# A change to a kernel

A Trainium2 kernel in Tile for eight cores. Each change is traced through the code before it is run; then its result is given, and at the end why.

## The inputs

From the reference program:

~~~python
kernel_name = 'mk_xattn_ffn_d1_seqx_r2_be86ed'
~~~

The reference program's inputs, by name, type and shape, before any split over the cores:

~~~text
x: bfloat16 [2, 2048, 512]
ctx_1024: bfloat16 [2, 77, 512]
mask_Bx1x1xS2_ff1: bfloat16 [2, 1, 1, 77]
L0_xattn_wq: bfloat16 [512, 512]
L0_xattn_bq: bfloat16 [512]
L0_xattn_wk: bfloat16 [512, 512]
L0_xattn_bk: bfloat16 [512]
L0_xattn_wv: bfloat16 [512, 512]
L0_xattn_bv: bfloat16 [512]
L0_xattn_wo: bfloat16 [512, 512]
L0_xattn_bo: bfloat16 [512]
L0_ffn_w_q: bfloat16 [512, 2048]
L0_ffn_bn_gamma: bfloat16 [2048]
L0_ffn_bn_beta: bfloat16 [2048]
L0_ffn_keys: bfloat16 [8, 128, 2, 128]
L0_ffn_down_embed: bfloat16 [16384, 512]
L0_ffn_up_embed: bfloat16 [16384, 512]
~~~

## The kernel

This version passes the check below.

~~~python
import concourse.bass as bass
import concourse.tile as tile
from concourse import mybir
F32 = mybir.dt.float32
F32R = mybir.dt.float32r
BF = mybir.dt.bfloat16
U16 = mybir.dt.uint16
U32 = mybir.dt.uint32
ALU = mybir.AluOpType
ACT = mybir.ActivationFunctionType
AX = mybir.AxisListType
GROUPS = [list(range(8))]
def input_shard_spec():
    return {
        "x": ("core_a", ("core_b", "hbm"), None),
        "ctx_1024": ("core_a", None, None),
        "mask_Bx1x1xS2_ff1": ("core_a", None, None, None),
    }
def kernel(tc, ins, outs):
    nc = tc.nc
    x_d = ins["x"][0]
    ctx_d = ins["ctx_1024"][0]
    mask_d = ins["mask_Bx1x1xS2_ff1"]
    wd_d, wu_d = ins["L0_ffn_down_embed"], ins["L0_ffn_up_embed"]
    out = outs[0]
    NT, H, S2 = 4, 16, 77
    ND = 288
    HSLOT, HSP = 24, 8
    from contextlib import ExitStack
    with ExitStack() as st:
        cp = st.enter_context(tc.sbuf_pool(name="const", bufs=1))
        wk = st.enter_context(tc.sbuf_pool(name="work", bufs=2))
        ps = st.enter_context(tc.psum_pool(name="ps", bufs=1))
        big = st.enter_context(tc.sbuf_pool(name="big", bufs=1))
        class At:
            def __init__(self, start, end):
                self.o, self.end = start, end
            def tile(self, shape, dt, name, **kw):
                n = 1
                for v in shape[1:]:
                    n *= v
                n = -(-n * {BF: 2, U16: 2}.get(dt, 4) // 32) * 32
                t = big.tile(shape, dt, name=name, tag=name, offset=self.o)
                self.o += n
                assert self.o <= self.end, (name, self.o, self.end)
                return t
        GEND = 128 * ND * 2
        SOFF = GEND + HSLOT * 4 * ND * 2
        XOFF = SOFF + 3 * 4096
        HEND = XOFF
        ap = At(65536, 65536 + 28672)
        sa = At(SOFF, HEND)
        def over(shape, dt, name, offset):
            return big.tile(shape, dt, name=name, tag=name, offset=offset)
        QOFF, KOFF = 32768, 65536 + 28672
        cnt = [0, 0]
        def psA(shape, dt=F32):
            cnt[0] += 1
            if cnt[0] % 5 < 3:
                return ps.tile(shape, dt, name="psA", tag="psA", bufs=3)
            return ps.tile(shape, dt, name="psG", tag="psG", bufs=2)
        def psB(shape, dt=F32):
            return ps.tile(shape, dt, name="psB", tag="psB", bufs=2)
        nc.scalar.preload_act_table_set("natural_log_exp_and_others")
        x_sb = over([128, NT, 512], BF, "x_sb", XOFF)
        xv = x_d.rearrange("(j p) d -> p j d", p=128)
        nc.sync.dma_start(out=x_sb[:, 0:2, :], in_=xv[:, 0:2, :])
        ctx_sb = ap.tile([S2, 512], BF, name="ctx_sb")
        nc.scalar.dma_start(out=ctx_sb[:], in_=ctx_d)
        nc.sync.dma_start(out=x_sb[:, 2:4, :], in_=xv[:, 2:4, :])
        early = ExitStack()
        ep = early.enter_context(tc.sbuf_pool(name="early", bufs=1))
        dn_own = ep.tile([128, 16, 512], BF, name="dn_own")
        dT_own = over([128, 16, 4, 128], BF, "dT_own", KOFF + 16384)
        wqf = over([128, 4, 2048], F32R, "wqf", 0)
        W = {}
        rzo = ap.o
        for n in ("wk", "wq", "wv", "wo"):
            W[n] = ap.tile([128, 4, 512], BF, name=n)
        def loadw(n, e):
            e.dma_start(out=W[n][:], in_=ins["L0_xattn_" + n].rearrange("(k p) e -> p k e", p=128))
        loadw("wk", nc.scalar)
        loadw("wq", nc.sync)
        pid = nc.sync.partition_id()
        for i in range(4):
            nc.sync.dma_start(out=dn_own[:, 4 * i:4 * i + 4, :], in_=wd_d[bass.ds(pid * 2048 + 512 * i, 512), :].rearrange("(i p) d -> p i d", p=128))
        loadw("wv", nc.sync)
        loadw("wo", nc.sync)
        rows = ap.tile([40, 128], BF, name="rows")
        nc.gpsimd.dma_start(out=rows[32:36, :], in_=ins["L0_xattn_bq"].rearrange("(e p) -> e p", p=128))
        nc.gpsimd.dma_start(out=rows[36:40, :], in_=ins["L0_xattn_bk"].rearrange("(e p) -> e p", p=128))
        nc.gpsimd.dma_start(out=rows[0:16, :], in_=ins["L0_ffn_bn_gamma"].rearrange("(e p) -> e p", p=128))
        nc.gpsimd.dma_start(out=rows[16:32, :], in_=ins["L0_ffn_bn_beta"].rearrange("(e p) -> e p", p=128))
        brow = ap.tile([1, 2, 512], BF, name="brow")
        mrep = ap.tile([128, S2], BF, name="mrep")
        nc.scalar.dma_start(out=mrep[:], in_=mask_d[0, 0, 0, :].partition_broadcast(128))
        mcol = ap.tile([S2, 1], BF, name="mcol")
        with nc.allow_non_contiguous_dma("mask column"):
            nc.scalar.dma_start(out=mcol[:], in_=mask_d[0, 0, 0, :].unsqueeze(1))
        nc.scalar.dma_start(out=brow[:, 0, :], in_=ins["L0_xattn_bv"][None, :])
        nc.scalar.dma_start(out=brow[:, 1, :], in_=ins["L0_xattn_bo"][None, :])
        wqb = over([128, 4, 2048], BF, "wqb", QOFF)
        wq_v = ins["L0_ffn_w_q"].rearrange("(k p) e -> p k e", p=128)
        for k in range(4):
            nc.sync.dma_start(out=wqb[:, k, :], in_=wq_v[:, k, :])
        keys_sb = ep.tile([128, 8, 256], BF, name="keys_sb")
        nc.sync.dma_start(out=keys_sb[:], in_=ins["L0_ffn_keys"].rearrange("h k p d -> k h (p d)"))
        ident = cp.tile([128, 128], BF, name="ident")
        nc.gpsimd.memset(ident[:], 1.0)
        nc.gpsimd.affine_select(out=ident[:], in_=ident[:], pattern=[[-1, 128]], compare_op=ALU.is_equal, fill=0.0, base=0, channel_multiplier=1)
        ones = cp.tile([128, 128], BF, name="ones")
        nc.vector.memset(ones[:], 1.0)
        epst = cp.tile([128, 1], F32, name="epst")
        nc.vector.memset(epst[:], 1e-5)
        iota8 = cp.tile([128, 8, 8], BF, name="iota8")
        nc.gpsimd.iota(iota8[:], pattern=[[1, 8], [0, 8]], base=0, channel_multiplier=0, allow_small_or_imprecise_dtypes=True)
        nm = ap.tile([128, NT, 128], BF, name="nm")
        nc.gpsimd.memset(nm[:], 0.0)
        identf = cp.tile([128, 128], F32, name="identf")
        nc.gpsimd.tensor_copy(identf[:], ident[:])
        selc = ap.tile([128, 4], F32, name="selc")
        nc.vector.tensor_reduce(selc[:], ident[:].rearrange("p (q g) -> p g q", g=32)[:, 0:4, :], axis=AX.X, op=ALU.add)
        sel = ap.tile([128, 4, S2], BF, name="sel")
        nc.vector.tensor_copy(sel[:], selc[:].unsqueeze(2).to_broadcast([128, 4, S2]))
        ENG = mybir.EngineType
        ms = ExitStack()
        ms.enter_context(tc.manual_schedule(engines={ENG.PE, ENG.DVE, ENG.Activation}))
        def ln_stats(mv, j, xin):
            st6 = wk.tile([128, 6], F32, name="st6", bufs=4)
            nc.vector.bn_stats(st6[:], xin)
            nc.vector.bn_aggr(mv[:, j, :], st6[:])
        def ln_rstd(rs, mv):
            nc.scalar.activation(rs, mv, ACT.Ln, bias=epst[:])
            nc.scalar.activation(rs, rs, ACT.Exp, scale=-0.5)
        def psX(hf, shape, dt=F32):
            if hf:
                return ps.tile(shape, dt, name="psG", tag="psG", bufs=2)
            return ps.tile(shape, dt, name="psA", tag="psA", bufs=3)
        SC = 32.0 ** -0.5
        colT = cp.tile([128, 40], F32, name="colT")
        mv1 = ap.tile([128, NT, 2], F32, name="mv1")
        rs1 = ap.tile([128, NT], F32, name="rs1")
        xnT = sa.tile([128, 4, 512], BF, name="xnT")
        qT = ep.tile([128, 4, 512], BF, name="qT")
        mb = ap.tile([128, S2], BF, name="mb")
        mcb = ap.tile([S2, 1], BF, name="mcb")
        mcf = ap.tile([S2, 1], F32, name="mcf")
        ctxT = ap.tile([128, 4, S2], BF, name="ctxT")
        kT = ap.tile([128, 4, S2], BF, name="kT")
        v_sb = ap.tile([S2, 512], BF, name="v_sb")
        nmT = ap.tile([128, 512], BF, name="nmT")
        aT = over([S2, 2, 4, 4, 256], BF, "aT", QOFF + 16384)
        cT = sa.tile([128, 4, 512], BF, name="cT")
        x1 = cp.tile([128, NT, 512], BF, name="x1")
        x2g = cp.tile([128, 4, 512], BF, name="x2g")
        x2T = ep.tile([128, 4, 512], F32R, name="x2T")
        x2Tb = cp.tile([128, 4, ND], BF, name="x2Tb")
        mv2 = cp.tile([128, NT, 2], F32, name="mv2")
        rs2 = cp.tile([128, NT], F32, name="rs2")
        xns = {}
        def xn(j):
            xns[j] = sa.tile([128, 512], BF, name="xn%d" % j)
            nc.vector.tensor_scalar(xns[j][:], x_sb[:, j, :], mv1[:, j, 0:1], rs1[:, j:j + 1], ALU.subtract, ALU.mult)
        def xnt(j, copy):
            pt = psB([128, 4, 128], BF)
            for k in range(4):
                nc.tensor.transpose(pt[:, k, :], xns[j][:, k * 128:(k + 1) * 128], ident[:])
            copy(xnT[:, :, j * 128:(j + 1) * 128], pt[:])
        def qhalf(hf, mm, dve):
            cs = slice(256 * hf, 256 * hf + 256)
            pq = psX(hf, [128, 2, 256])
            for m in range(2):
                for k in range(4):
                    nc.tensor.matmul(pq[:, m, :], W["wq"][:, k, (2 * mm + m) * 128:(2 * mm + m + 1) * 128], xnT[:, k, cs], start=(k == 0), stop=(k == 3))
            for m in range(2):
                c = 32 + 2 * mm + m
                if m and dve:
                    nc.vector.tensor_scalar(qT[:, 2 * mm + m, cs], pq[:, m, :], SC, colT[:, c:c + 1], ALU.mult, ALU.add)
                else:
                    nc.scalar.activation(qT[:, 2 * mm + m, cs], pq[:, m, :], ACT.Identity, scale=SC, bias=colT[:, c:c + 1])
        def rowmax(j, q):
            pq = psX(j // 2, [128, 4, S2])
            r = slice(32 * q, 32 * q + 32)
            nc.tensor.matmul(pq[:], ones[32 * q:32 * q + 1, :], mb[32 * q:32 * q + 1, :].unsqueeze(1).to_broadcast([1, 4, S2]), start=True, stop=False)
            for g in range(4):
                nc.tensor.matmul(pq[:, g, :], qT[r, g, j * 128:(j + 1) * 128], kT[r, g, :], start=False, stop=(g == 3))
            nc.vector.tensor_reduce(nm[:, j, 32 * q:32 * q + 4], pq[:], axis=AX.X, op=ALU.max, negate=True)
        def nmt(j):
            pt = psB([128, 128], BF)
            nc.tensor.transpose(pt[:], nm[:, j, :], ident[:])
            nc.scalar.copy(nmT[:, j * 128:(j + 1) * 128], pt[:])
        def exps(hf, gp_, q):
            cs = slice(256 * hf, 256 * hf + 256)
            r = slice(32 * q, 32 * q + 32)
            pq = psX(hf, [S2, 2, 256])
            for g in range(2):
                nc.tensor.matmul(pq[:, g, :], kT[r, 2 * gp_ + g, :], qT[r, 2 * gp_ + g, cs], start=True, stop=False)
                nc.tensor.matmul(pq[:, g, :], sel[r, 2 * gp_ + g, :], nmT[r, cs], start=False, stop=True)
            nc.scalar.activation(aT[:, hf, q, 2 * gp_:2 * gp_ + 2, :], pq[:], ACT.Exp, bias=mcf[:])
        def context(hf, gp_):
            cs = slice(256 * hf, 256 * hf + 256)
            pz, pc = psB([128, 2, 256]), psB([128, 2, 256])
            for q in range(4):
                nc.tensor.matmul(pz[32 * q:32 * q + 32, :, :], ones[:S2, :32], aT[:, hf, q, 2 * gp_:2 * gp_ + 2, :], start=True, stop=True)
            rz = over([128, 2, 256], F32, "rz%d%d" % (hf, gp_), rzo + 2048 * (2 * hf + gp_))
            nc.scalar.activation(rz[:], pz[:], ACT.Ln)
            nc.scalar.activation(rz[:], rz[:], ACT.Exp, scale=-1.0)
            for q in range(4):
                for g in range(2):
                    h = 4 * (2 * gp_ + g) + q
                    nc.tensor.matmul(pc[32 * q:32 * q + 32, g, :], v_sb[:, h * 32:h * 32 + 32], aT[:, hf, q, 2 * gp_ + g, :], start=True, stop=True)
            nc.vector.tensor_tensor(cT[:, 2 * gp_:2 * gp_ + 2, cs], pc[:], rz[:], ALU.mult)
        pos, x2fs = {}, {}
        def xres(j):
            pos[j] = psX(j // 2, [128, 512])
            nc.tensor.matmul(pos[j][:], ident[:], x_sb[:, j, :], start=True, stop=False)
            nc.tensor.matmul(pos[j][:], ones[0:1, :], brow[:, 1, :], start=False, stop=False)
        def xwo(j):
            for k in range(4):
                nc.tensor.matmul(pos[j][:], cT[:, k, j * 128:(j + 1) * 128], W["wo"][:, k, :], start=False, stop=(k == 3))
            ln_stats(mv2, j, pos[j][:])
            ln_rstd(rs2[:, j:j + 1], mv2[:, j, 1:2])
        def x2norm(j):
            x2fs[j] = over([128, 512], F32, "x2f%d" % j, rzo + 2048 * j)
            nc.vector.tensor_scalar(x2fs[j][:], pos[j][:], mv2[:, j, 0:1], rs2[:, j:j + 1], ALU.subtract, ALU.mult)
        def x2t(j, copy):
            pt = psB([128, 4, 128])
            for k in range(4):
                nc.tensor.transpose(pt[:, k, :], x2fs[j][:, k * 128:(k + 1) * 128], identf[:])
            copy(x2T[:, :, j * 128:(j + 1) * 128], pt[:])
        dT_all = nc.dram_tensor("dT_all", [4, 8, 128, 2048], BF)
        def downT(i, copy):
            pt = ps.tile([128, 2, 4, 128], BF, name="acc", tag="acc", bufs=1)
            for ii in range(2):
                for k in range(4):
                    nc.tensor.transpose(pt[:, ii, k, :], dn_own[:, 2 * i + ii, k * 128:(k + 1) * 128], ident[:])
            copy(dT_own[:, 2 * i:2 * i + 2, :, :], pt[:])
        def send_dT(cc, sem, i, n):
            c, f = i // 4, (i % 4) * 512
            cc.remote_dma_broadcast_einops(dT_all[c][:, :, f:f + 512 * n], dT_own[:, i:i + n, :, :].rearrange("p i k e -> p (i k e)"), remote_sem=sem, repeat="R p f -> S R p f")
            return lambda: cc.wait_inc(sem, 16, acquire=[dT_all[c][:, :, f:f + 512 * n]])
        def send_late(i, n):
            with tc.collective(replica_groups=GROUPS, shared_outs=[dT_all[i // 4]], sems=1, stream="dT") as cc:
                send_dT(cc, cc.sems[0], i, n)()
        keysT = over([128, 16, 128], F32R, "keysT", KOFF)
        def run(gen):
            while True:
                try:
                    next(gen)
                except StopIteration as e:
                    return e.value
        def keyst(p, hh):
            pt = psB([128, 4, 128], BF)
            for h in range(4):
                nc.tensor.transpose(pt[:, h, :], keys_sb[:, hh * 4 + h, p * 128:(p + 1) * 128], ident[:])
            nc.vector.tensor_copy(keysT[:, p * 8 + hh * 4:p * 8 + hh * 4 + 4, :], pt[:])
        V, A = nc.vector.tensor_copy, nc.scalar.copy
        def warm(n):
            pw = ps.tile([128, 4, 128], F32, name="acc", tag="acc", bufs=1)
            for _ in range(n):
                nc.tensor.matmul(pw[:], ones[:], ones[:].unsqueeze(1).to_broadcast([128, 4, 128]), start=True, stop=True)
        for j in range(4):
            ln_stats(mv1, j, x_sb[:, j, :])
            if j % 2:
                ln_rstd(rs1[:, j - 1:j + 1], mv1[:, j - 1:j + 1, 1])
        nc.vector.tensor_scalar(mb[:], mrep[:], 1.0, 1.0e9, ALU.subtract, ALU.mult)
        xn(0)
        xn(1)
        warm(17)
        pg = psB([128, 40], BF)
        nc.tensor.transpose(pg[:], rows[:], ident[:40, :40])
        pt = psB([128, 4, S2 + 1], BF)
        for k in range(4):
            nc.tensor.transpose(pt[:, k, :S2], ctx_sb[:, k * 128:(k + 1) * 128], ident[:S2, :S2])
        nc.vector.tensor_copy(colT[:], pg[:])
        nc.vector.tensor_copy(ctxT[:], pt[:, :, :S2])
        nc.vector.tensor_scalar(colT[:, 32:36], colT[:, 32:36], SC, None, ALU.mult)
        xnt(0, A)
        xnt(1, V)
        xn(2)
        xn(3)
        pk = ps.tile([128, 4, S2], F32, name="acc", tag="acc", bufs=1)
        for m in range(4):
            for k in range(4):
                nc.tensor.matmul(pk[:, m, :], W["wk"][:, k, m * 128:(m + 1) * 128], ctxT[:, k, :], start=(k == 0), stop=(k == 3))
        for m in range(4):
            nc.vector.tensor_scalar(kT[:, m, :], pk[:, m, :], colT[:, 36 + m:37 + m], None, ALU.add)
        qhalf(0, 0, True)
        qhalf(0, 1, True)
        xnt(2, A)
        xnt(3, A)
        nc.vector.tensor_scalar(mcb[:], mcol[:], 1.0, 1.0e9, ALU.subtract, ALU.mult)
        nc.vector.tensor_copy(mcf[:], mcb[:])
        pv = psB([S2, 512])
        for q in range(4):
            rowmax(0, q)
            nc.tensor.matmul(pv[:], ctxT[:, q, :], W["wv"][:, q, :], start=(q == 0), stop=False)
        nc.tensor.matmul(pv[:], ones[0:1, :S2], brow[:, 0, :], start=False, stop=True)
        nc.scalar.copy(v_sb[:], pv[:])
        qhalf(1, 0, False)
        nmt(0)
        for q in range(4):
            rowmax(1, q)
        qhalf(1, 1, False)
        nmt(1)
        with tc.collective(replica_groups=GROUPS, shared_outs=[dT_all[c] for c in range(3)], sems=6, stream="dT") as cc:
            arr = []
            def down(i, copy):
                downT(i, copy)
                if i < 6:
                    arr.append(send_dT(cc, cc.sems[i], 2 * i, 2))
            down(0, A)
            for q in range(4):
                exps(0, 0, q)
                rowmax(2, q)
            for q in range(4):
                exps(0, 1, q)
                if q == 0:
                    nmt(2)
                rowmax(3, q)
            down(1, V)
            nmt(3)
            context(0, 0)
            for q in range(4):
                exps(1, 0, q)
            context(0, 1)
            down(2, V)
            for q in range(4):
                exps(1, 1, q)
            xres(0)
            xres(1)
            down(3, V)
            xwo(0)
            xwo(1)
            down(4, V)
            context(1, 0)
            x2norm(0)
            x2norm(1)
            context(1, 1)
            down(5, V)
            x2t(0, A)
            x2t(1, V)
            for j in (0, 1):
                nc.scalar.copy(x1[:, j, :], pos[j][:])
            xres(2)
            xres(3)
            xwo(2)
            xwo(3)
            down(6, V)
            x2norm(2)
            x2norm(3)
            x2t(2, A)
            x2t(3, V)
            down(7, A)
            for i in range(4):
                keyst(i // 2, i % 2)
            for j in (2, 3):
                nc.scalar.copy(x1[:, j, :], pos[j][:])
            nc.scalar.copy(x2g[:, 0, :], x2fs[0][:])
            for v in range(3):
                nc.scalar.copy(x2g[0:96, 1 + v, :], x2fs[1][0:96, :])
            for v in range(3):
                nc.sync.dma_start(out=x2g[96:128, 1 + v, :], in_=x2g[32 * v:32 * v + 32, 1, :])
            for w in arr:
                w()
        for k in range(4):
            nc.gpsimd.tensor_copy(wqf[:, k, :], wqb[:, k, :])
        q2 = big.tile([128, 16, 512], F32R, name="q2", tag="q2", offset=QOFF)
        bnA = cp.tile([128, 16], F32, name="bnA")
        bcol = cp.tile([128, 16], F32R, name="bcol")
        halves = [list(range(4)) + list(range(8, 12)), list(range(4, 8)) + list(range(12, 16))]
        allsts = []
        def bn(hh):
            av = allsts[hh][:].rearrange("p r (e o s) -> p e r o s", o=2, s=3)
            tm = wk.tile([128, 8, 8, 2], F32, name="tm", bufs=1)
            s1 = wk.tile([128, 8], F32, name="s1")
            s2 = wk.tile([128, 8], F32, name="s2")
            s3 = wk.tile([128, 8], F32, name="s3")
            mm = wk.tile([128, 8], F32, name="mm")
            yy = wk.tile([128, 8], F32, name="yy")
            iy = wk.tile([128, 8], U32, name="iy")
            nc.vector.tensor_reduce(s1[:], av[:, :, :, :, 1], axis=AX.XY, op=ALU.add)
            yield 0.2, 0
            nc.vector.tensor_tensor(tm[:], av[:, :, :, :, 1], av[:, :, :, :, 1], ALU.mult)
            nc.vector.tensor_reduce(s3[:], av[:, :, :, :, 2], axis=AX.XY, op=ALU.add)
            nc.vector.tensor_reduce(s2[:], tm[:], axis=AX.XY, op=ALU.add)
            yield 0.5, 0
            nc.vector.tensor_scalar(s1[:], s1[:], 1.0 / 16, None, ALU.mult)
            nc.vector.scalar_tensor_tensor(s2[:], s2[:], 256.0, s3[:], ALU.mult, ALU.add)
            nc.vector.tensor_tensor(mm[:], s1[:], s1[:], ALU.mult)
            nc.vector.scalar_tensor_tensor(s2[:], s2[:], 1.0 / 4096, mm[:], ALU.mult, ALU.subtract)
            nc.vector.tensor_scalar(s2[:], s2[:], 0.0, 1e-5, ALU.max, ALU.add)
            yield 0.1, 0
            if hh == 0:
                nc.scalar.activation(yy[:], s2[:], ACT.Ln)
                nc.scalar.activation(yy[:], yy[:], ACT.Exp, scale=-0.5)
            else:
                nc.vector.tensor_scalar(iy[:], s2[:].bitcast(U32), 1, None, ALU.logical_shift_right)
                nc.vector.tensor_scalar(yy[:].bitcast(U32), iy[:], -1.0, float(0x5F3759DF), ALU.mult, ALU.add)
                for _ in range(3):
                    nc.vector.tensor_tensor(mm[:], yy[:], yy[:], ALU.mult)
                    yield 0.1, 0
                    nc.vector.scalar_tensor_tensor(mm[:], mm[:], -0.5, s2[:], ALU.mult, ALU.mult)
                    nc.vector.scalar_tensor_tensor(yy[:], mm[:], 1.5, yy[:], ALU.add, ALU.mult)
                    yield 0.2, 0
            def cols(t):
                return t.rearrange("p (a b h) -> p a b h", a=2, b=2)[:, :, hh, :]
            y2, m2 = yy[:].rearrange("p (a h) -> p a h", a=2), s1[:].rearrange("p (a h) -> p a h", a=2)
            nc.vector.tensor_tensor(cols(bnA[:]), y2, cols(colT[:, 0:16]), ALU.mult)
            nc.vector.tensor_tensor(mm[:].rearrange("p (a h) -> p a h", a=2), m2, cols(bnA[:]), ALU.mult)
            nc.vector.tensor_tensor(cols(bcol[:]), cols(colT[:, 16:32]), mm[:].rearrange("p (a h) -> p a h", a=2), ALU.subtract)
        ks = over([128, 16, 128], F32R, "ks", KOFF + 8192)
        def norm(hh):
            for i, e in enumerate(halves[hh]):
                if i % 2 and not hh:
                    nc.scalar.activation(ks[:, e, :], keysT[:, e, :], ACT.Identity, scale=bnA[:, e:e + 1])
                else:
                    nc.vector.tensor_scalar(ks[:, e, :], keysT[:, e, :], bnA[:, e:e + 1], None, ALU.mult)
        for hh in range(2):
            stats = cp.tile([128, 8, 6], F32, name="stats%d" % hh)
            allst = over([128, 8, 48], F32, "allst%d" % hh, XOFF + 1536 * hh)
            allsts.append(allst)
            for i, e in enumerate(halves[hh]):
                pq = psA([128, 512])
                for k in range(4):
                    nc.tensor.matmul(pq[:], wqf[:, k, e * 128:(e + 1) * 128], x2T[:, k, :], start=(k == 0), stop=(k == 3))
                nc.vector.bn_stats(stats[:, i, :], pq[:])
                nc.scalar.copy(q2[:, e, :], pq[:])
                if hh and i == 4:
                    run(bn(0))
                    norm(0)
                    nc.vector.tensor_copy(x2Tb[:, :, 0:256], x2T[:, :, 256:512])
                    nc.vector.tensor_copy(x2Tb[:, :, 256:288], x2T[:, :, 224:256])
            with tc.collective(replica_groups=GROUPS, shared_outs=[allst[:]], sems=1) as cc:
                (recv,) = cc.sems
                cc.remote_dma_broadcast_einops(allst[:], stats[:].rearrange("p e s -> p (e s)"), remote_sem=recv, repeat="R p f -> S p R f")
                cc.wait_inc(recv, 16, acquire=[allst[:]])
            for i in range(2):
                send_late(12 + 2 * hh + i, 1)
        idx_all = cp.tile([128, 2, 64], U32, name="idx_all")
        dups = [cp.tile([128, 3, 128 if j else 64], F32, name="dup%d" % j) for j in range(NT)]
        def sims(j, h0, nh, p):
            pq = ps.tile([128, nh, 128], F32, name="psA", tag="psA", bufs=3)
            e0 = p * 8 + h0
            for h in range(nh):
                e = e0 + h
                nc.tensor.matmul(pq[:, h, :], q2[:, e, j * 128:(j + 1) * 128], ks[:, e, :], start=True, stop=False)
                nc.tensor.matmul(pq[:, h, :], bcol[:, e:e + 1].to_broadcast([128, 128]), keysT[:, e, :], start=False, stop=True)
            return pq
        def maxes(pq, m8, i8, p, nh, off=0):
            for h in range(nh + 1):
                if h < nh:
                    nc.vector.max(m8[:, p, off + h, :], pq[:, h, :])
                if h:
                    nc.vector.max_index(i8[:, p, off + h - 1, :], m8[:, p, off + h - 1, :], pq[:, h - 1, :])
                yield (0.42 if 0 < h < nh else 0.21), 0
        def m8i8(nh):
            return wk.tile([128, 2, nh, 8], F32, name="m8"), wk.tile([128, 2, nh, 8], U16, name="i8")
        def decode(j, h0, nh, m8, i8):
            n8 = nh * 8
            sl = slice(h0 * 8, h0 * 8 + n8)
            asc = wk.tile([128, nh, 8, 8], F32, name="asc", bufs=1)
            nc.vector.tensor_tensor(asc[:], m8[:, 0].unsqueeze(3).to_broadcast([128, nh, 8, 8]),
                                    m8[:, 1].unsqueeze(2).to_broadcast([128, nh, 8, 8]), ALU.add)
            yield 0.07 * nh + 0.06, 0
            s8 = wk.tile([128, nh, 8], F32, name="s8")
            p8 = wk.tile([128, n8], U16, name="p8")
            if8 = wk.tile([128, 2 * nh, 8, 8], BF, name="if8", bufs=1)
            clock["a"] += 0.12 * nh
            nc.scalar.copy(if8[:], i8[:].rearrange("p i h k -> p (i h) k").unsqueeze(3).to_broadcast([128, 2 * nh, 8, 8]))
            av = asc[:].rearrange("p h i j -> p h (i j)")
            for h in range(nh + 1):
                if h < nh:
                    nc.vector.max(s8[:, h, :], av[:, h, :])
                if h:
                    nc.vector.max_index(p8[:, h * 8 - 8:h * 8], s8[:, h - 1, :], av[:, h - 1, :])
                yield (0.29 if 0 < h < nh else 0.15), 0
            th = wk.tile([128, nh, 8], F32, name="th")
            nc.vector.tensor_tensor(th[:], s8[:], s8[:, :, 0:1].to_broadcast([128, nh, 8]), ALU.subtract)
            nc.scalar.activation(th[:], th[:], ACT.Tanh, scale=0.5)
            pij = wk.tile([128, 2, n8], U16, name="pij")
            nc.vector.tensor_scalar(pij[:, 0, :], p8[:], 3, None, ALU.logical_shift_right)
            nc.vector.tensor_scalar(pij[:, 1, :], p8[:], 7, None, ALU.bitwise_and)
            yield 0.5, 0
            pf = wk.tile([128, 2 * nh, 8], BF, name="pf", bufs=1)
            nc.vector.tensor_copy(pf[:], pij[:].rearrange("p i (h s) -> p (i h) s", s=8))
            eq = wk.tile([128, 2 * nh, 8, 8], BF, name="eq", bufs=1)
            nc.vector.tensor_tensor(eq[:], pf[:].unsqueeze(2).to_broadcast([128, 2 * nh, 8, 8]),
                                    iota8[:].unsqueeze(1).to_broadcast([128, 2 * nh, 8, 8]), ALU.is_equal)
            yield 0.07 * nh + 0.2, 0
            nc.vector.tensor_tensor(eq[:], eq[:], if8[:], ALU.mult)
            yield 0.07 * nh + 0.08, 0
            nc.vector.tensor_tensor(eq[:, :, 0:4], eq[:, :, 0:4], eq[:, :, 4:8], ALU.add)
            yield 0.035 * nh + 0.08, 0
            nc.vector.tensor_tensor(eq[:, :, 0:2], eq[:, :, 0:2], eq[:, :, 2:4], ALU.add)
            yield 0.02 * nh + 0.08, 0
            dp = dups[j]
            nc.vector.tensor_tensor(dp[:, 0:2, sl].rearrange("p i (h s) -> p i h s", s=8),
                                    eq[:, :, 0].rearrange("p (i h) s -> p i h s", i=2), eq[:, :, 1].rearrange("p (i h) s -> p i h s", i=2), ALU.add)
            yield 0.02 * nh + 0.08, 0
            if j < 2:
                nc.vector.scalar_tensor_tensor(idx_all[:, j, sl], dp[:, 0, sl], 128.0, dp[:, 1, sl], ALU.mult, ALU.add)
            yield 0.12, 0
            return th
        def softmax(j, h0, nh, th):
            sl = slice(h0 * 8, h0 * 8 + nh * 8)
            t3 = wk.tile([128, nh, 8], F32, name="t3")
            nc.vector.tensor_scalar(t3[:], th[:], -1.0, 1.0, ALU.mult, ALU.add)
            nc.vector.reciprocal(t3[:], t3[:])
            yield 0.06 * nh + 0.2, 0
            nc.vector.scalar_tensor_tensor(th[:], th[:], 1.0, t3[:], ALU.add, ALU.mult)
            ssum = wk.tile([128, nh], F32, name="ssum")
            nc.vector.tensor_reduce(ssum[:], th[:], axis=AX.X, op=ALU.add)
            nc.vector.reciprocal(ssum[:], ssum[:])
            yield 0.4, 0
            nc.vector.tensor_tensor(dups[j][:, 2, sl].rearrange("p (h k) -> p h k", k=8), th[:], ssum[:].unsqueeze(2).to_broadcast([128, nh, 8]), ALU.mult)
            yield 0.15, 0
        def topk0(h0, nh):
            m8, i8 = m8i8(nh)
            for p in range(2):
                yield from maxes(sims(0, h0, nh, p), m8, i8, p, nh)
            return (yield from decode(0, h0, nh, m8, i8))
        clock = {"d": 0.0, "p": 0.0, "a": 0.0}
        th0 = run(topk0(0, 1))
        clock["a"] = 0.0
        ms.close()
        early.close()
        gp = st.enter_context(tc.sbuf_pool(name="gath", bufs=4))
        oh = st.enter_context(tc.sbuf_pool(name="oneh", bufs=2))
        o_sb = over([128, NT, 512], BF, "o_sb", XOFF)
        identz = cp.tile([128, 3, 128], BF, name="identz")
        nc.gpsimd.memset(identz[:], 0.0)
        for v in range(3):
            nc.gpsimd.tensor_copy(identz[0:96, v, :], ident[0:96, :])
            nc.gpsimd.tensor_copy(identz[96:128, v, 32 * v:32 * v + 32], ident[96:128, 96:128])
        idxr = cp.tile([128, 48], U32, name="idxr")
        gater = cp.tile([128, 48], F32, name="gater")
        iotaM = cp.tile([128, 128, 8], BF, name="iotaM")
        nc.gpsimd.iota(iotaM[:], pattern=[[1, 128], [0, 8]], base=0, channel_multiplier=0, allow_small_or_imprecise_dtypes=True)
        GA = over([128, 2, 128, 64], BF, "GA", 0)
        GC = over([128, 128, 32], BF, "GC", 65536)
        GB = []
        def gblock(b):
            if b < 2:
                return GA[:, b]
            if b == 4:
                return GC[:]
            if not GB:
                GB.append(over([128, 2, 128, 64], BF, "GB", 32768))
            return GB[0][:, b - 2]
        GS = 8
        NG = 14
        acc = {}
        def group(g):
            if g < 8:
                return g * GS, idx_all[:, 0, :], dups[0][:, 2, :], x2g[:, 0, :], 0, g == 0, g == 7, ident[:]
            v = (g - 8) // 2
            return (g - 8) * GS, idxr[:], gater[:], x2g[:, 1 + v, :], 1, g == 8, g == 13, identz[:, v, :]
        gds, gus, hvs, avs, dgs = {}, {}, {}, {}, {}
        def gather(n):
            up, i = n
            s0, idx = group(i // 8)[:2]
            if not up:
                t = gp.tile([128, 512], BF, name="gd", bufs=8)
                src = wd_d
                gds[i] = t
            else:
                t = gp.tile([128, 512], BF, name="gu", bufs=7)
                src = wu_d
                gus[i] = t
            c = s0 + i % 8
            nc.gpsimd.indirect_dma_start(out=t[:], out_offset=None, in_=src[:, :], in_offset=bass.IndirectOffsetOnAxis(ap=idx[:, c:c + 1], axis=0))
        scrs = {}
        def dot(n):
            g, k = n // 8, n % 8
            if k == 0:
                hvs[g] = wk.tile([128, GS], F32, name="hv")
            scr = gp.tile([128, 512], BF, name="scr", bufs=4)
            scrs[n] = scr
            nc.vector.tensor_tensor(scr[:], gds.pop(n)[:], group(g)[3], ALU.mult)
        def dsum(n):
            g, k = n // 8, n % 8
            scr = scrs.pop(n)
            nc.scalar.activation(scr[:], scr[:], ACT.Identity, accum_out=hvs[g][:, k:k + 1])
        def dot1(n):
            g, k = n // 8, n % 8
            if k == 0:
                hvs[g] = wk.tile([128, GS], F32, name="hv")
            scr = gp.tile([128, 512], BF, name="scr", bufs=4)
            nc.vector.scalar_tensor_tensor(scr[:], gds.pop(n)[:], 1.0, group(g)[3], ALU.mult, ALU.mult, accum_out=hvs[g][:, k:k + 1])
        def act_g(g):
            avs[g] = wk.tile([128, GS], F32, name="av_")
            nc.scalar.activation(avs[g][:], hvs[g][:], ACT.Gelu_apprx_tanh)
        def av_g(g):
            s0, _, gates = group(g)[:3]
            nc.vector.tensor_tensor(avs[g][:], avs[g][:], gates[:, s0:s0 + GS], ALU.mult)
        def diag(g, k):
            dg = gp.tile([128, 128], BF, name="dg", bufs=5)
            if gate_done[0] or clock["a"] < clock["d"]:
                clock["a"] += 0.3
                nc.scalar.activation(dg[:], group(g)[7], ACT.Identity, scale=avs[g][:, k:k + 1])
            else:
                nc.vector.tensor_scalar(dg[:], group(g)[7], avs[g][:, k:k + 1], None, ALU.mult)
                clock["d"] += 0.16
            dgs[g, k] = dg
        def mm_up(g, k):
            _, _, _, _, a, first, last, _ = group(g)
            if first and k == 0:
                acc[a] = ps.tile([128, 512], F32, name="acc", tag="acc", bufs=1)
            nc.tensor.matmul(acc[a][:], dgs.pop((g, k))[:], gus.pop(8 * g + k)[:], start=(first and k == 0), stop=(last and k == 7))
            if last and k == 7:
                n = 96 if a else 128
                nc.vector.tensor_tensor(o_sb[:n, a, :], acc[a][:n], x1[:n, a, :], ALU.add)
        odr = nc.dram_tensor("odr", [8, 128, 512], BF)
        def out_view(j, a):
            return out[a].rearrange("(r j p) d -> j r p d", j=NT, p=128)[j]
        def send0():
            dst = odr[:, :, :]
            with tc.collective(replica_groups=GROUPS, shared_outs=[dst], sems=1, stream="out") as cc:
                cc.remote_dma_broadcast_einops(dst, o_sb[:, 0, :], remote_sem=cc.sems[0], repeat="R p f -> S R p f")
                cc.wait_inc(cc.sems[0], 16, acquire=[dst])
            for a in range(2):
                nc.sync.dma_start(out=out_view(0, a), in_=dst[a * 4:a * 4 + 4])
        def send_rest(tiles):
            ev = [over([128, 8, 512], BF, "every%d" % j, 8192 * j) for j in tiles]
            with tc.collective(replica_groups=GROUPS, shared_outs=[e[:] for e in ev], sems=len(tiles), stream="out") as cc:
                for sem, e, j in zip(cc.sems, ev, tiles):
                    cc.remote_dma_broadcast_einops(e[:], o_sb[:, j, :], remote_sem=sem, repeat="R p f -> S p R f")
                for sem, e in zip(cc.sems, ev):
                    cc.wait_inc(sem, 16, acquire=[e[:]])
            for e, j in zip(ev, tiles):
                for a in range(2):
                    (nc.scalar if a else nc.sync).dma_start(out=out_view(j, a).rearrange("r p d -> p r d"), in_=e[:, a * 4:a * 4 + 4, :])
        def picksT(j):
            dp = dups[j]
            nc.vector.tensor_copy(dp[:, :, 64:128], dp[:, :, 0:64])
            pt = ps.tile([128, 3, 128], F32, name="psG", tag="psG", bufs=2)
            for i in range(3):
                nc.tensor.transpose(pt[:, i, :], dp[:, i, :], identf[:])
            yield 0.2, 0.5
            S = oh.tile([128, 3, 64], BF, name="S", bufs=3)
            yield 0, 0
            yield 0, 0
            for a in range(2):
                r = slice(64 * a, 64 * a + 64)
                if j == 1:
                    nc.vector.tensor_copy(S[r, :, :16], pt[r, :, 96 + 16 * a:112 + 16 * a])
                else:
                    nc.vector.tensor_copy(S[r, :, :].rearrange("p i (u t) -> p i u t", t=32),
                                          pt[r, :, :].rearrange("p i (u a t) -> p i u a t", a=2, t=32)[:, :, :, a, :])
            yield 0.5, 0
            if j == 1:
                return [(S, 0, 4, 16)]
            return [(S, 32 * u, 2 * j - 4 + u, 32) for u in range(2)]
        def onehots(S, p0):
            U = oh.tile([128, 128, 8], BF, name="U", bufs=3)
            V = oh.tile([128, 128, 8], BF, name="V", bufs=3)
            bc = [S[:, i, p0:p0 + 8].unsqueeze(1).to_broadcast([128, 128, 8]) for i in range(3)]
            nc.vector.tensor_tensor(V[:], iotaM[:], bc[1], ALU.is_equal)
            yield 0.63, 0
            nc.vector.tensor_tensor(U[:], iotaM[:], bc[0], ALU.is_equal)
            yield 0.63, 0
            nc.vector.tensor_tensor(V[:], V[:], bc[2], ALU.mult)
            yield 0.63, 0
            return U, V
        def gmm(UV, q, b, t, hn):
            U, V = UV
            tag = "psA" if q else "psG"
            pgs = [ps.tile([128, 4, 128], F32, name=tag, tag=tag, bufs=3 if q else 2) for a in range(2)]
            for p in range(4):
                for a in range(2):
                    r = slice(64 * a, 64 * a + 64)
                    nc.tensor.matmul(pgs[a][:, p, :], V[r, :, 4 * q + p], U[r, :, 4 * q + p], start=True, stop=True)
            for a in range(2):
                ta = t + a * hn + 4 * q
                clock["a"] += 0.48
                nc.scalar.copy(gblock(b)[:, :, ta:ta + 4].rearrange("p x t -> p t x"), pgs[a][:])
        def gates(jobs):
            pend = None
            for S, o, b, hn in jobs:
                for p0 in range(0, hn, 8):
                    UV = yield from onehots(S, o + p0)
                    if pend:
                        for q in range(2):
                            gmm(pend[0], q, *pend[1:])
                            yield 0, 0.45
                    pend = (UV, b, p0, hn)
            for q in range(2):
                gmm(pend[0], q, *pend[1:])
                yield 0, 0.45
        def dve_led():
            late = [softmax(0, 0, 1, th0)]
            def weave(gen):
                n = 0
                while True:
                    try:
                        v = next(gen)
                    except StopIteration as e:
                        return e.value
                    yield v
                    n += 1
                    if n > 3 and late:
                        w = next(late[0], None)
                        if w is None:
                            late.pop(0)
                        else:
                            yield w
            m8, i8 = m8i8(3)
            pqs = [sims(0, 1, 3, p) for p in range(2)]
            def bn1():
                yield from bn(1)
                norm(1)
                yield 1.8, 0
            late.append(bn1())
            for p in range(2):
                yield from weave(maxes(pqs[p], m8, i8, p, 3))
            th = yield from weave(decode(0, 1, 3, m8, i8))
            while late:
                yield from late.pop(0)
            late.append(softmax(0, 1, 3, th))
            halfs = [(0, 4, p) for p in range(2)] + [(j, h0, p) for j in (2, 1, 3) for p in range(2) for h0 in (0, 4)]
            j, h0, p = halfs[0]
            nxt = sims(j, h0, 4, p)
            yield 0, 0.5
            Ss = []
            def finish(j, h0, nh, th):
                yield from softmax(j, h0, nh, th)
                if j == 1:
                    ix, gt = idx_all[:, 1, :], dups[1][:, 2, :]
                    for v in range(3):
                        c, t = slice(16 * v, 16 * v + 16), slice(32 * v, 32 * v + 32)
                        nc.sync.dma_start(out=idxr[96:128, c], in_=ix[t, 48:64])
                        nc.sync.dma_start(out=gater[96:128, c], in_=gt[t, 48:64])
                    nc.vector.tensor_copy(idxr[0:96, :], ix[0:96, 0:48])
                    nc.vector.tensor_copy(gater[0:96, :], gt[0:96, 0:48])
                    yield 0.2, 0
                if j:
                    us = yield from picksT(j)
                    if j < 3:
                        late.append(gates(us))
                    else:
                        Ss.extend(us)
            for i, (j, h0, p) in enumerate(halfs):
                pq = nxt
                if i + 1 < len(halfs):
                    j1, h1, p1 = halfs[i + 1]
                    nxt = sims(j1, h1, 4, p1)
                    if i + 2 == len(halfs):
                        sims_done[0] = True
                nh = 8 if j else 4
                if p == 0 and (h0 == 0 or j == 0):
                    m8, i8 = m8i8(nh)
                yield 0, 0.5
                yield from weave(maxes(pq, m8, i8, p, 4, h0 if j else 0))
                if p == 1 and h0 == 4:
                    h = 0 if j else 4
                    th = yield from weave(decode(j, h, nh, m8, i8))
                    late.append(finish(j, h, nh, th))
            while late:
                g = late.pop(0)
                v = next(g, None)
                if v is not None:
                    late.append(g)
                    yield v
            yield from gates(Ss)
        chunks = [(c, r) for c in range(4) for r in range(8)]
        Hc = {}
        Hd = nc.dram_tensor("Hd", [HSP, 128, 4 * ND], BF)
        gate_done, sims_done = [False], [False]
        ns = [0]
        def stream(name):
            ns[0] += 1
            return over([128, 4, 512], BF, "%s%d" % (name, ns[0]), SOFF + 4096 * (ns[0] % 3))
        def hidden(i):
            c, r = chunks[i]
            dT = stream("dT")
            nc.sync.dma_start(out=dT[:].rearrange("p i e -> p (i e)"), in_=dT_all[c, r])
            sp = 14 <= i < 14 + HSP
            slot = 6 + i % 2 if 14 <= i < 24 else i if i < 6 else i + 10 if i < 14 else i - 16
            h = over([128, 4, ND], BF, "H%d" % i, GEND + slot * 4 * ND * 2)
            for il in range(4):
                ph = psB([128, ND])
                for k in range(4):
                    nc.tensor.matmul(ph[:], dT[:, il, k * 128:(k + 1) * 128], x2Tb[:, k, :], start=(k == 0), stop=(k == 3))
                nc.scalar.activation(h[:, il, :], ph[:], ACT.Gelu_apprx_tanh)
                clock["a"] += 0.33
                yield 0.75 if i < 16 else 0.55
            if sp:
                nc.sync.dma_start(out=Hd[i - 14], in_=h[:].rearrange("p i t -> p (i t)"))
            else:
                Hc[i] = h
        def reload(i):
            Hc[14 + i] = over([128, 4, ND], BF, "R%d" % i, GEND + (i if i < 6 else i + 10) * 4 * ND * 2)
            nc.sync.dma_start(out=Hc[14 + i][:].rearrange("p i t -> p (i t)"), in_=Hd[i])
        accs = []
        def upload(i):
            c, r = chunks[i]
            up = stream("up")
            ix0 = r * 16 + c * 4
            nc.sync.dma_start(out=up[:], in_=wu_d[ix0 * 128:(ix0 + 4) * 128, :].rearrange("(i p) d -> p i d", p=128))
            return up
        def gated(i):
            c, r = chunks[i]
            ix0 = r * 16 + c * 4
            h = Hc[i]
            for Gx, t0 in ((GA, 0), (GB[0], 128)):
                hv = h[:, :, t0:t0 + 128].rearrange("p i (b t) -> p i b t", t=64)
                nc.vector.tensor_tensor(hv, hv, Gx[:, :, ix0:ix0 + 4, :].rearrange("p b i t -> p i b t"), ALU.mult)
            nc.vector.tensor_tensor(h[:, :, 256:], h[:, :, 256:], GC[:, ix0:ix0 + 4, :], ALU.mult)
        def pe_led():
            for i in range(32):
                while i >= 24 and not sims_done[0]:
                    yield None
                yield from hidden(i)
            while not gate_done[0]:
                yield None
            accs.extend(ps.tile([128, ND], F32, name="psA", tag="psA", bufs=3) for m in range(3))
            accs.append(ps.tile([128, ND], F32, name="psG", tag="psG", bufs=2))
            order = list(range(14)) + list(range(14 + HSP, 32)) + list(range(14, 14 + HSP))
            gated(order[0])
            for n, i in enumerate(order):
                if n + 1 < 32:
                    gated(order[n + 1])
                up = upload(i)
                for il in range(4):
                    for m in range(4):
                        nc.tensor.matmul(accs[m][:], up[:, il, m * 128:(m + 1) * 128], Hc[i][:, il, :], start=(n == 0 and il == 0), stop=(n == 31 and il == 3))
                    yield 0.6
                if n < HSP:
                    reload(n)
        def dense_out():
            oT = over([128, 4, ND], F32, "oT", 40960)
            for m in range(4):
                (nc.vector.tensor_copy if m % 2 else nc.scalar.copy)(oT[:, m, :], accs[m][:])
            for j, t0, r0 in ((2, 0, 0), (3, 128, 0), (1, 160, 96)):
                pt = psB([128, 4, 128])
                for m in range(4):
                    nc.tensor.transpose(pt[:, m, :], oT[:, m, t0:t0 + 128], identf[:])
                nc.vector.tensor_tensor(o_sb[r0:, j, :], pt[r0:].rearrange("p m d -> p (m d)"), x1[r0:, j, :], ALU.add)
        ENG = mybir.EngineType
        with tc.manual_schedule(engines={ENG.PE, ENG.DVE, ENG.Activation, ENG.Pool}):
            dq, pq_ = dve_led(), pe_led()
            events = {}
            t = 0.0
            def fill(t):
                while True:
                    moved = False
                    if clock["d"] < t and not gate_done[0]:
                        v = next(dq, None)
                        if v is None:
                            gate_done[0] = True
                        else:
                            clock["d"] = clock["d"] + v[0]
                            clock["p"] += v[1]
                        moved = True
                    if clock["p"] < t:
                        v = next(pq_, "end")
                        if v is None or v == "end":
                            clock["p"] = max(clock["p"], t)
                        else:
                            clock["p"] += v
                        moved = True
                    if not moved:
                        return
            def at(n, fn, *a):
                events.setdefault(n, []).append((fn, a))
            N = 8 * NG
            seq = [(0, i) for i in range(8)] + [(1, i) for i in range(7)] + [(0, i) for i in range(8, 18)]
            for i in range(7, N):
                seq += [(0, i + 11)] * (i + 11 < N) + [(1, i)]
            pos = {u: n for n, u in enumerate(seq)}
            for i in range(N):
                at(pos[0, i] + 4, dot, i)
                g, k = i // 8, i % 8
                if k == 7:
                    n = pos[0, i] + 7
                    at(n, act_g, g)
                    at(n + 3, av_g, g)
                    for kk in range(8):
                        m = max(n + 4 + 2 * kk, pos[1, 8 * g + kk] + 2)
                        at(m, diag, g, kk)
                        at(m + 2, mm_up, g, kk)
            fill(0.0)
            for n in range(len(seq) + 32):
                if n < len(seq):
                    gather(seq[n])
                elif n == len(seq):
                    send0()
                for fn, a in events.pop(n, ()):
                    if fn is dot and (gate_done[0] or clock["a"] > clock["d"] + 0.5):
                        fn = dot1
                    elif fn is dot:
                        clock["a"] += 0.61
                        at(n + 2, dsum, *a)
                    fn(*a)
                    clock["d"] += {dot: 0.4, dot1: 0.66, av_g: 0.1}.get(fn, 0)
                    clock["p"] += {mm_up: 0.26}.get(fn, 0)
                t += 0.96
                clock["d"] = max(clock["d"], t - 3)
                clock["p"] = max(clock["p"], t - 3)
                clock["a"] = max(clock["a"], t - 3)
                fill(t)
            fill(1e9)
            dense_out()
            send_rest((2, 3, 1))
~~~

## The check

Each version is built for the chip and then run in the instruction-level simulator with its race detector on. The run must end, and the outputs must be finite and agree with the reference within bounds. A version can fail by a data race, a semaphore race, a deadlock, NaN or inf, wrong values, a read of memory that it has not written, or a refusal by the build. The simulator fills memory that was never written with NaN and refuses most reads of bytes that still belong to an earlier tile. Tile gives a tile its slot at its first write; tiles of one tag take their slots in the order in which the code first writes them, while other ready work may be reordered; a deadlock over slots is found when the kernel is built.

## Change 1, to the kernel above

~~~diff
--- before.py
+++ after.py
@@ -56,11 +56,13 @@
         cnt = [0, 0]
         def psA(shape, dt=F32):
             cnt[0] += 1
-            if cnt[0] % 5 < 3:
-                return ps.tile(shape, dt, name="psA", tag="psA", bufs=3)
+            if cnt[0] % 7 in (0, 2, 5):
+                return ps.tile(shape, dt, name="psB", tag="psB", bufs=3)
+            if cnt[0] % 7 in (1, 4):
+                return ps.tile(shape, dt, name="psA", tag="psA", bufs=2)
             return ps.tile(shape, dt, name="psG", tag="psG", bufs=2)
         def psB(shape, dt=F32):
-            return ps.tile(shape, dt, name="psB", tag="psB", bufs=2)
+            return ps.tile(shape, dt, name="psB", tag="psB", bufs=3)
         nc.scalar.preload_act_table_set("natural_log_exp_and_others")
         x_sb = over([128, NT, 512], BF, "x_sb", XOFF)
         xv = x_d.rearrange("(j p) d -> p j d", p=128)
@@ -135,7 +137,7 @@
         def psX(hf, shape, dt=F32):
             if hf:
                 return ps.tile(shape, dt, name="psG", tag="psG", bufs=2)
-            return ps.tile(shape, dt, name="psA", tag="psA", bufs=3)
+            return ps.tile(shape, dt, name="psA", tag="psA", bufs=2)
         SC = 32.0 ** -0.5
         colT = cp.tile([128, 40], F32, name="colT")
         mv1 = ap.tile([128, NT, 2], F32, name="mv1")
@@ -418,6 +420,9 @@
                     nc.vector.tensor_scalar(ks[:, e, :], keysT[:, e, :], bnA[:, e:e + 1], None, ALU.mult)
         for hh in range(2):
             stats = cp.tile([128, 8, 6], F32, name="stats%d" % hh)
+            if not hh:
+                nc.vector.tensor_copy(x2Tb[:, :, 0:256], x2T[:, :, 256:512])
+                nc.vector.tensor_copy(x2Tb[:, :, 256:288], x2T[:, :, 224:256])
             allst = over([128, 8, 48], F32, "allst%d" % hh, XOFF + 1536 * hh)
             allsts.append(allst)
             for i, e in enumerate(halves[hh]):
@@ -429,8 +434,7 @@
                 if hh and i == 4:
                     run(bn(0))
                     norm(0)
-                    nc.vector.tensor_copy(x2Tb[:, :, 0:256], x2T[:, :, 256:512])
-                    nc.vector.tensor_copy(x2Tb[:, :, 256:288], x2T[:, :, 224:256])
+                    nc.scalar.preload_act_table_set("gelu_apprx_tanh_and_others")
             with tc.collective(replica_groups=GROUPS, shared_outs=[allst[:]], sems=1) as cc:
                 (recv,) = cc.sems
                 cc.remote_dma_broadcast_einops(allst[:], stats[:].rearrange("p e s -> p (e s)"), remote_sem=recv, repeat="R p f -> S p R f")
@@ -440,7 +444,7 @@
         idx_all = cp.tile([128, 2, 64], U32, name="idx_all")
         dups = [cp.tile([128, 3, 128 if j else 64], F32, name="dup%d" % j) for j in range(NT)]
         def sims(j, h0, nh, p):
-            pq = ps.tile([128, nh, 128], F32, name="psA", tag="psA", bufs=3)
+            pq = ps.tile([128, nh, 128], F32, name="psA", tag="psA", bufs=2)
             e0 = p * 8 + h0
             for h in range(nh):
                 e = e0 + h
@@ -666,7 +670,7 @@
         def gmm(UV, q, b, t, hn):
             U, V = UV
             tag = "psA" if q else "psG"
-            pgs = [ps.tile([128, 4, 128], F32, name=tag, tag=tag, bufs=3 if q else 2) for a in range(2)]
+            pgs = [ps.tile([128, 4, 128], F32, name=tag, tag=tag, bufs=2) for a in range(2)]
             for p in range(4):
                 for a in range(2):
                     r = slice(64 * a, 64 * a + 64)
@@ -814,8 +818,7 @@
                 yield from hidden(i)
             while not gate_done[0]:
                 yield None
-            accs.extend(ps.tile([128, ND], F32, name="psA", tag="psA", bufs=3) for m in range(3))
-            accs.append(ps.tile([128, ND], F32, name="psG", tag="psG", bufs=2))
+            accs.extend(ps.tile([128, ND], F32, name=n, tag=n, bufs=2) for n in ("psA", "psA", "psG", "psG"))
             order = list(range(14)) + list(range(14 + HSP, 32)) + list(range(14, 14 + HSP))
             gated(order[0])
             for n, i in enumerate(order):
~~~

### Trace

1. Hunks in order.
 - H1: `psA()` rotates over `cnt % 7`: 0, 2, 5 go to tag psB, 1 and 4 to psA, 3 and 6 to psG. psB becomes `bufs=3`, psA `bufs=2`.
 - H2: `psX(0)` takes psA with `bufs=2`.
 - H3: the two `x2Tb` copies move ahead of the `hh == 0` statistics loop.
 - H4: at `hh == 1, i == 4`, the copies are replaced by `nc.scalar.preload_act_table_set("gelu_apprx_tanh_and_others")`.
 - H5: `sims` takes psA with `bufs=2`.
 - H6: `gmm` takes two tiles of one tag, `bufs=2` for both psA and psG.
 - H7: `accs` become two psA and two psG tiles.

2. PSUM space. Before: psA 3 + psG 2 + psB 2 + acc 1 = 8 banks. After: 2 + 2 + 3 + 1 = 8. The Trainium skill gives 8 banks of 2 KiB per partition. The largest tile, `[128, 512]` F32, is exactly 2 KiB. Every tag is used with one count everywhere: psB 3, psA 2, psG 2 (`picksT` and `psX(1)` already had 2). Space closes.

3. H1, trips of the statistics loop. `cnt` 1..16 gives psA, psB, psG, psA, psB, psG, psB, psA, psB, and so on. Each `pq` is read by `bn_stats` and `nc.scalar.copy(q2...)` directly after its four matmuls, so no tile waits for a later one. The first psA tile needs `pos[0]` or `pos[1]` free. Their last readers, the `x1` copies for `j in (0, 1)`, are earlier on ScalarE. The first psG tile likewise follows the copies for `j in (2, 3)`. Closed.

4. H2: do two psA slots suffice in the attention phase? `qhalf(0, ..)`, `rowmax(0/1, q)` and `exps(0, ..)` each use one tile and emit its readers at once. `xres(0)` and `xres(1)` then hold both slots until the `x1` copies. Between them only `context` and `x2t` (psB), `exps(1, ..)` (psG, issued before) and `downT` (acc) take PSUM. `context` holds two psB tiles out of three. Closed, with no spare slot.

5. H3: are all columns of `x2T` written before the moved copies? They read columns 224 to 512. `x2t(0..3)` write 0:128 through 384:512 and precede the copies in the code. Tile draws the ScalarE-to-VectorE dependency. `x2Tb` sits in the const pool and its first reader is `hidden`, much later. Closed.

6. H4: does the table preload harm a function? What follows on ScalarE is Copy, Identity, Tanh and Gelu_apprx_tanh, since `bn(1)` takes the VectorE shift path. The Trainium skill's page on ScalarE says the compiler puts a load before an activation that needs one, and mentions a gelu_apprx_tanh set apart from gelu. Whether the exact set name is accepted is not shown in the printed lines. It is spelt like the others. Nothing here points to a failure.

7. H7: all four accumulators are taken after `gate_done[0]`, so every `sims` and `gmm` tile has had its readers emitted. Two per tag fit two slots. `dense_out` takes psB only. Closed.

8. H5 and H6 together. In the `halfs` loop, `nxt = sims(j1, h1, 4, p1)` is issued before `pq` is consumed. With `bufs=2`, `pq` and `nxt` fill psA. `gmm` with `q == 1` needs two more psA tiles, and its matmuls alternate: `pgs[0]` p=0, `pgs[1]` p=0, `pgs[0]` p=1, and so on. So `pgs[0]` is not releasable before `pgs[1]` is written. Question: when does such a `gmm` run while `nxt` is alive, and does VectorE reach `maxes(nxt)` without needing that `gmm`?

9. Counting the woven turns. `weave` takes a step of `late[0]` from n = 4 on. `maxes` with 4 heads yields 5 times, so it gives 2 turns per half. `halfs` is 0,1: j=0; 2..5: j=2; 6..9: j=1; 10..13: j=3.
 - `softmax(0, 1, 3, th)`: 3 yields plus the ending turn, over trips 0 and 1.
 - The decode of j=0 at trip 1 finds `late` empty.
 - `finish(0)`: 3 yields plus the ending turn, over trips 2 and 3.
 - The decode of j=2 at trip 5 finds `late` empty, then `finish(2)` is appended.
 - `finish(2)`: softmax 3 yields, `picksT` 4, total 7. Turns at trips 6..9 number 8. The eighth runs `late.append(gates(us))` and ends.
 So `gates` for j=2 begins inside the decode of j=1 at trip 9.

10. Decode of j=1, nh=8, yields: 1 (asc) + 9 (max loop) + 1 (pij) + 6 (eq, mult, two adds, dp, idx) = 17. Turns at n = 4..17 are 14. The steps of `gates`:
 - turns 1–3: `onehots` 0;
 - 4–6: `onehots` 1;
 - 7: `gmm` 0 with q=0 (psG);
 - 8: `gmm` 0 with q=1 (psA);
 - 9–11: `onehots` 2;
 - 12, 13: `gmm` 1 with q=0 and q=1;
 - 14: the V write of `onehots` 3.

11. Slots at turn 8. `nxt`, the `sims` of trip 10, was emitted on TensorE at the top of trip 9 and owns one psA slot. Its readers, `maxes` of trip 10, come on VectorE after the whole decode. `pgs[0]` of `gmm` 0 takes the other slot, freed by trip 9's `maxes`. `pgs[1]` has only the slot of `nxt` to wait for. With the former three slots there were exactly two free here.

12. Does that wait close into a cycle? V comes from `oh.tile(..., name="V", bufs=3)`. `onehots` 3 reuses the slot of `onehots` 0, whose readers include `V[r, :, 4 * q + p]` of `gmm` 0 with q=1. The `manual_schedule` over PE, DVE, Activation and Pool keeps the code's order on each engine. So:
 - TensorE: `gmm` 0 q=1 into `pgs[1]` waits for `maxes` of trip 10 to release `nxt`;
 - VectorE: `maxes` of trip 10 comes after the V write of turn 14;
 - that V write waits for the remaining matmuls of `gmm` 0 q=1.
 The cycle is closed. The `fill` interleaving changes what else lies between, but not this order within `dve_led`.

13. Other links tighten it. `nc.scalar.copy(gblock(b)..., pgs[a][:])` for that tile blocks ScalarE, so any `av_g` behind it on VectorE waits for an `act_g` queued after the copy. These depend on the clock values; the cycle of step 12 does not.

14. Weighing. Space, the moved copies, the preload and the accumulators close. The one fault is that psA's two slots cannot hold `nxt` and both `gmm` halves. It is present in the emitted order whatever the timing, and a slot deadlock is found when the kernel is built. The forecast is a deadlock over psA, met in the decode of j=1.

Verdict before the run: it deadlocks (chance of passing: 4 in 100).

### Result

The version deadlocked.

~~~text
concourse.bass_interp.DeadlockException: Deadlock detected!
Tile dT20_2640 (needed by I-2641, InstDMACopy from kernel.py::781) is waiting for a slot of tag 'dT20' (without tag= or offset=, a tile's tag is its name) of pool 'big' (bufs=1); live tiles on the bytes of that tag's free slots: dT17_2385.
Tile dT21_2708 (needed by I-2709, InstDMACopy from kernel.py::781) is waiting for a slot of tag 'dT21' (without tag= or offset=, a tile's tag is its name) of pool 'big' (bufs=1); live tiles on the bytes of that tag's free slots: dT18_2481.
Tile psA_2435 (needed by I-2437, InstMatmult from kernel.py::677) is waiting for a slot of tag 'psA' (without tag= or offset=, a tile's tag is its name) of pool 'ps' (bufs=2); all of that tag's slots are held by psA_2181, psA_2434.
Tile dT22_2817 (needed by I-2818, InstDMACopy from kernel.py::781) is waiting for a slot of tag 'dT22' (without tag= or offset=, a tile's tag is its name) of pool 'big' (bufs=1); live tiles on the bytes of that tag's free slots: dT19_2546.
Tile R0_4086 (needed by I-4087, InstDMACopy from kernel.py::798) is waiting for a slot of tag 'R0' (without tag= or offset=, a tile's tag is its name) of pool 'big' (bufs=1); live tiles on the bytes of that tag's free slots: H0_1113.
Tile gu_2698 (needed by I-2701, InstDMACopy from kernel.py::576) is waiting for a slot of tag 'gu' (without tag= or offset=, a tile's tag is its name) of pool 'gath' (bufs=7); all of that tag's slots are held by gu_2375, gu_2427, gu_2472, gu_2511, gu_2569, gu_2614, gu_2655.
Tile R1_4129 (needed by I-4130, InstDMACopy from kernel.py::798) is waiting for a slot of tag 'R1' (without tag= or offset=, a tile's tag is its name) of pool 'big' (bufs=1); live tiles on the bytes of that tag's free slots: H1_1172.
If the tiles on a line above must be live at the same time, raise bufs= for their tag or give some of them another tag.
[cut]
~~~

## Trying a fix

Steps 11 and 12 found this fault. `psA_2435`, needed by I-2437 at `kernel.py::677`, the matmul in `gmm`, is `pgs[1]`; likely `psA_2181` is `nxt` and `psA_2434` is `pgs[0]`. The waiting `dT`, `gu` and `R` tiles are likely consequences behind the stalled engines.

~~~diff
--- before.py
+++ after.py
@@ -670,6 +670,6 @@
         def gmm(UV, q, b, t, hn):
             U, V = UV
-            tag = "psA" if q else "psG"
-            pgs = [ps.tile([128, 4, 128], F32, name=tag, tag=tag, bufs=2) for a in range(2)]
+            tag = "psB" if q else "psG"
+            pgs = [ps.tile([128, 4, 128], F32, name=tag, tag=tag, bufs=3 if q else 2) for a in range(2)]
             for p in range(4):
                 for a in range(2):
~~~

The q=1 pair moves to psB, which then serves only `hidden` and `gmm`; both emit every reader before yielding, so no psB tile waits for a later one. psA keeps just `pq` and `nxt`. Banks stay at 2 + 2 + 3 + 1 = 8. The remaining risk is psG, where `picksT` holds a tile over yields, but that already stood in the passing kernel. The preload is a smaller doubt, so a pass is expected. Chance of passing: 90 in 100.

The patched version passed the check.

The run confirms that this `gmm` pair on psB removes the deadlock; the patched version was not run on a chip. It cures the fault without reordering the code, and gives up psB slots that `hidden` had to itself. "Serves only `hidden` and `gmm`" and "keeps just `pq` and `nxt`" describe the `halfs` loop and the gate work after it. Before that, the attention phase and the statistics loop use both tags, and `sims` for j=0 takes psA. After `gate_done[0]`, two `accs` take psA and `dense_out` takes psB.

## Why change 1 failed

The deciding rule, shown at work by the message, is that a slot is reused only after its holder's readers. Here `pgs[1]` waits for the `maxes` that read `nxt`. On VectorE those come after a write of V that waits for the matmuls into `pgs[1]`. In the first passing kernel `bufs=3` held `nxt` and both `pgs`. On psB the pair shares slots only with the tiles of `hidden`, whose ScalarE readers are emitted before a yield. No `sims` tile is there to be waited for, so the link from `pgs[1]` to `maxes` is gone.

On a chip. The build stops while the instructions are being ordered, so no program exists and nothing reaches a chip.

The trace in hindsight. The forecast was right. Step 12 decided it, on the counts of steps 9 to 11. These recount correctly: 2 turns per half, 7 yields of `finish(2)` against 8 turns, 17 decode yields giving 14 turns, `gmm` with q=1 on turn 8, and the fourth V write on turn 14. Step 6 left the preloaded table-set name open; the patched version keeps that line, so it is accepted. Step 13's further links rest on clock values and are not needed; the printed part of the message does not show which VectorE instruction stalled first.

To carry over. When a change lowers a tag's `bufs` or moves more tiles onto the tag, count the tiles alive at each woven point: a tile issued ahead plus a pair filled by alternating matmuls needs three slots if the early tile's reader comes, in engine order, behind something that waits for the pair.
